# A change to a kernel

A Trainium2 kernel in Tile for eight cores. Each change is traced through the code before it is run; then its result is given, and at the end why.

## The reference

~~~python
import numpy as np
import jax
import jax.numpy as jnp
def _softmax(x, axis=-1):
    return jax.nn.softmax(x, axis=axis)
def _gelu(x):
    return jax.nn.gelu(x, approximate=True)
def _silu(x):
    return jax.nn.silu(x)
def _sigmoid(x):
    return jax.nn.sigmoid(x)
def _layernorm(x, axis=-1, eps=1e-05):
    m = jnp.mean(x, axis=axis, keepdims=True)
    v = jnp.var(x, axis=axis, keepdims=True)
    return (x - m) / jnp.sqrt(v + eps)
def _scatter_add(tgt, idx, src, axis=0):
    return tgt.at[idx].add(src)
def _segment_sum(src, seg, n):
    return jax.ops.segment_sum(src, seg, n)
kernel_name = 'mk_prb_d1_jaxref_r8_406f87'
def setup_float32(seed: int=0):
    np.random.seed(seed)
    _w = jnp.asarray
    def _L0_attn_setup():
        import jax, jax.numpy as jnp
        import numpy as np
        D_MODEL = 128
        H = 16
        BZ = 64
        key = jax.random.key(0)
        ks = jax.random.split(key, 9)
        B, N = (4, 512)
        s = 1.0 / np.sqrt(D_MODEL)
        x = jax.random.normal(ks[0], (B, N, D_MODEL), jnp.float32)
        Wq = jax.random.normal(ks[1], (D_MODEL, D_MODEL), jnp.float32) * s
        Wk = jax.random.normal(ks[2], (D_MODEL, D_MODEL), jnp.float32) * s
        Wv = jax.random.normal(ks[3], (D_MODEL, D_MODEL), jnp.float32) * s
        Wo = jax.random.normal(ks[4], (D_MODEL, D_MODEL), jnp.float32) * s
        bq = jax.random.normal(ks[5], (D_MODEL,), jnp.float32) * 0.01
        bk = jax.random.normal(ks[6], (D_MODEL,), jnp.float32) * 0.01
        bv = jax.random.normal(ks[7], (D_MODEL,), jnp.float32) * 0.01
        bo = jax.random.normal(ks[8], (D_MODEL,), jnp.float32) * 0.01
        return {'x': x, 'Wq': Wq, 'bq': bq, 'Wk': Wk, 'bk': bk, 'Wv': Wv, 'bv': bv, 'Wo': Wo, 'bo': bo}
    _L0_attn_in = _L0_attn_setup()
    def _L0_ffn_setup():
        import jax, jax.numpy as jnp
        import numpy as np
        BS, L, D = (4, 256, 128)
        H, E, K = (8, 16, 2)
        HD = D // H
        I = 512 // H
        key = jax.random.key(0)
        ks = jax.random.split(key, 10)
        s = lambda k, shp, fan: jax.random.normal(k, shp, jnp.float32) / np.sqrt(fan)
        return {'x': jax.random.normal(ks[0], (BS, L, D), jnp.float32), 'Wm': s(ks[1], (D, D), D), 'bm': jnp.zeros((D,), jnp.float32), 'expert_emb': jax.random.normal(ks[2], (HD, E), jnp.float32), 'W1': s(ks[3], (E, HD, I), HD), 'b1': jnp.zeros((E, I), jnp.float32), 'W2': s(ks[4], (E, I, HD), I), 'b2': jnp.zeros((E, HD), jnp.float32), 'Wo': s(ks[5], (D, D), D), 'bo': jnp.zeros((D,), jnp.float32)}
    _L0_ffn_in = _L0_ffn_setup()
    _d = {'L0_attn_x': _L0_attn_in['x'], 'L0_attn_Wq': _L0_attn_in['Wq'], 'L0_attn_bq': _L0_attn_in['bq'], 'L0_attn_Wk': _L0_attn_in['Wk'], 'L0_attn_bk': _L0_attn_in['bk'], 'L0_attn_Wv': _L0_attn_in['Wv'], 'L0_attn_bv': _L0_attn_in['bv'], 'L0_attn_Wo': _L0_attn_in['Wo'], 'L0_attn_bo': _L0_attn_in['bo'], 'L0_ffn_Wm': _L0_ffn_in['Wm'], 'L0_ffn_bm': _L0_ffn_in['bm'], 'L0_ffn_expert_emb': _L0_ffn_in['expert_emb'], 'L0_ffn_W1': _L0_ffn_in['W1'], 'L0_ffn_b1': _L0_ffn_in['b1'], 'L0_ffn_W2': _L0_ffn_in['W2'], 'L0_ffn_b2': _L0_ffn_in['b2'], 'L0_ffn_Wo': _L0_ffn_in['Wo'], 'L0_ffn_bo': _L0_ffn_in['bo']}
    _x0 = _d['L0_attn_x']
    _d['L0_attn_x'] = jax.random.normal(jax.random.fold_in(jax.random.key(0), 1), (16, 512, 128), dtype=_x0.dtype)
    del _x0
    return _d
def reference_float32(L0_attn_x, L0_attn_Wq, L0_attn_bq, L0_attn_Wk, L0_attn_bk, L0_attn_Wv, L0_attn_bv, L0_attn_Wo, L0_attn_bo, L0_ffn_Wm, L0_ffn_bm, L0_ffn_expert_emb, L0_ffn_W1, L0_ffn_b1, L0_ffn_W2, L0_ffn_b2, L0_ffn_Wo, L0_ffn_bo):
    def _L0_attn_ref(x, Wq, bq, Wk, bk, Wv, bv, Wo, bo):
        import jax, jax.numpy as jnp
        import numpy as np
        D_MODEL = 128
        H = 16
        BZ = 64
        B, N, _ = x.shape
        Dh = D_MODEL // H
        nb = N // BZ
        scale = 1.0 / jnp.sqrt(jnp.asarray(Dh, x.dtype))
        q = (x @ Wq + bq).reshape(B, N, H, Dh).transpose(0, 2, 1, 3)
        k = (x @ Wk + bk).reshape(B, N, H, Dh).transpose(0, 2, 1, 3)
        v = (x @ Wv + bv).reshape(B, N, H, Dh).transpose(0, 2, 1, 3)
        qb = q.reshape(B, H, nb, BZ, Dh)
        kb = k.reshape(B, H, nb, BZ, Dh)
        vb = v.reshape(B, H, nb, BZ, Dh)
        att0 = jnp.einsum('bhqd,bhkd->bhqk', qb[:, :, 0], k) * scale
        out0 = jnp.einsum('bhqk,bhkd->bhqd', jax.nn.softmax(att0, axis=-1), v)
        bi = jnp.arange(1, nb)
        widx = jnp.stack([bi, bi - 1, jnp.minimum(bi + 1, nb - 1)], axis=1)
        kw = kb[:, :, widx]
        vw = vb[:, :, widx]
        ones = jnp.ones_like(bi, dtype=bool)
        valid = jnp.stack([ones, ones, bi + 1 <= nb - 1], axis=1)
        att = jnp.einsum('bhnqd,bhnwkd->bhnqwk', qb[:, :, 1:], kw) * scale
        att = jnp.where(valid[None, None, :, None, :, None], att, -jnp.inf)
        p = jax.nn.softmax(att.reshape(B, H, nb - 1, BZ, 3 * BZ), axis=-1)
        p = p.reshape(B, H, nb - 1, BZ, 3, BZ)
        outw = jnp.einsum('bhnqwk,bhnwkd->bhnqd', p, vw)
        out = jnp.concatenate([out0[:, :, None], outw], axis=2)
        out = out.reshape(B, H, N, Dh).transpose(0, 2, 1, 3).reshape(B, N, D_MODEL)
        return out @ Wo + bo
    def _L0_ffn_ref(x, Wm, bm, expert_emb, W1, b1, W2, b2, Wo, bo):
        import jax, jax.numpy as jnp
        import numpy as np
        BS, L, D = (4, 256, 128)
        H, E, K = (8, 16, 2)
        HD = D // H
        I = 512 // H
        bs, L_, d = x.shape
        h = x @ Wm + bm
        t = h.reshape(bs * L_ * H, HD)
        logits = t @ expert_emb
        w = jax.nn.softmax(logits, axis=-1)
        topw, topi = jax.lax.top_k(w, K)
        hmid = jax.nn.gelu(jnp.einsum('td,edi->tei', t, W1) + b1, approximate=False)
        eo = jnp.einsum('tei,eio->teo', hmid, W2) + b2
        sel = jnp.take_along_axis(eo, topi[:, :, None], axis=1)
        comb = (sel * topw[:, :, None]).sum(axis=1)
        out = comb.reshape(bs, L_, d)
        return out @ Wo + bo
    x = L0_attn_x
    xn = _layernorm(x, axis=-1)
    x = x + _L0_attn_ref(xn, L0_attn_Wq, L0_attn_bq, L0_attn_Wk, L0_attn_bk, L0_attn_Wv, L0_attn_bv, L0_attn_Wo, L0_attn_bo) + _L0_ffn_ref(xn, L0_ffn_Wm, L0_ffn_bm, L0_ffn_expert_emb, L0_ffn_W1, L0_ffn_b1, L0_ffn_W2, L0_ffn_b2, L0_ffn_Wo, L0_ffn_bo)
    return x
_drawn_inputs = setup_float32
def setup_float32(seed=0):
    import zlib
    import numpy as np
    out = dict(_drawn_inputs(seed))
    spreads = {'L0_ffn_bm': (0.0, 0.1),
     'L0_ffn_b1': (0.0, 0.1),
     'L0_ffn_b2': (0.0, 0.1),
     'L0_ffn_bo': (0.0, 0.1)}
    factors = {'L0_attn_bq': 38.231, 'L0_attn_bk': 64.0, 'L0_attn_bv': 5.843, 'L0_attn_bo': 6.164}
    for name, (base, spread) in spreads.items():
        noise = np.random.default_rng([zlib.crc32(name.encode()), seed]).standard_normal(out[name].shape)
        drawn = base * np.exp(spread * noise) if base else spread * noise
        out[name] = jnp.asarray(drawn.astype(out[name].dtype))
    for name, factor in factors.items():
        out[name] = (out[name] * factor).astype(out[name].dtype)
    return out
def setup_inputs():
    return {k: jnp.asarray(v).astype(jnp.bfloat16) for k, v in setup_float32(0).items()}
def reference(**inputs):
    out = reference_float32(**{k: v.astype(jnp.float32) for k, v in inputs.items()})
    return jax.tree.map(lambda v: v.astype(jnp.bfloat16), out)
~~~

## The kernel

This version passes the check below. Parts that the changes do not touch are left out, as marked.

~~~python
import contextlib
import numpy as np
import ml_dtypes
import concourse.bass as bass
import concourse.tile as tile
from concourse import mybir
from concourse.libnrt import (
    PhysicalAddress,
    get_dma_mask_from_physical,
    logical_to_physical_core_id,
)
dt = mybir.dt
AF = mybir.ActivationFunctionType
OP = mybir.AluOpType
AX = mybir.AxisListType
ENG = mybir.EngineType
BF, F32 = dt.bfloat16, dt.float32
NB = 2
T = 512
NT = 4
NEG = -1.0e9
BOUND = 75.0
SCALE = 8.0 ** -0.5
EPS = 1e-5
def input_shard_spec():
    return {"L0_attn_x": (("core_a", "core_b", "hbm"), None, None)}
# ... lines 27 to 44 left out
    for gq in range(2):
# ... lines 46 to 49 left out
def kernel(tc, ins, outs):
    nc = tc.nc
    V, S, G, PE, SP = nc.vector, nc.scalar, nc.gpsimd, nc.tensor, nc.sync
    I = ins
# ... lines 54 to 57 left out
    ml_d = [nc.dram_tensor(f"ml_scratch{b}", [2, 2, 8, 4, T], BF) for b in range(NB)]
    mg_d = [nc.dram_tensor(f"mg_scratch{b}", [2, 2, 8, 4, T], BF) for b in range(NB)]
    t_d = [nc.dram_tensor(f"t_scratch{b}", [2, 16, 4, T], BF) for b in range(NB)]
    with contextlib.ExitStack() as st:
# ... lines 62 to 64 left out
        ps = psum.enter_context(tc.tile_pool(name="ps", bufs=1, space=bass.MemoryType.PSUM))
        def ct(shape, d, name):
            return const.tile(shape, d, name=name)
        def wt(shape, d, name, tag=None, bufs=1):
            return work.tile(shape, d, name=name, tag=tag, bufs=bufs) if tag else work.tile(shape, d, name=name)
        def big(name):
            return ps.tile([128, 1024], F32, name=name, tag="s", bufs=3)
        def bank1(shape, d, name):
            if late:
                return late[0].tile(shape, d, name=name, tag="o", bufs=2)
            return ps.tile(shape, d, name=name, tag="m", bufs=1)
        late = []
        class Bank:
            def __init__(self):
                self.first = None
            def mm(self, o, a, b, **kw):
                i = PE.matmul(o, a, b, start=self.first is None, stop=True, skip_group_check=True, **kw)
                if self.first is None:
                    self.first = i
                return i
# ... lines 85 to 97 left out
        SP.dma_start(out=x[0][:], in_=I["L0_attn_x"][0].rearrange("(p n) c -> p n c", n=NT))
        S.dma_start(out=cf[:], in_=cf_d[:, :])
        SP.dma_start(out=x[1][:], in_=I["L0_attn_x"][1].rearrange("(p n) c -> p n c", n=NT))
        SP.dma_start(out=wk[:], in_=I["L0_attn_Wk"][:, :])
        SP.dma_start(out=wq[:], in_=I["L0_attn_Wq"][:, :])
        SP.dma_start(out=wm[:], in_=I["L0_ffn_Wm"][:, :])
        SP.dma_start(out=cb[:], in_=cb_d[:, :])
        for gq in range(2):
# ... lines 106 to 109 left out
        SP.dma_start(out=bmc[:], in_=I["L0_ffn_bm"][:].unsqueeze(1))
        SP.dma_start(out=wv[:], in_=I["L0_attn_Wv"][:, :])
        SP.dma_start(out=emb[:], in_=I["L0_ffn_expert_emb"][:, :].unsqueeze(0).to_broadcast([8, 16, 16]))
# ... lines 113 to 116 left out
        G.dma_start(out=bqc[:], in_=I["L0_attn_bq"][:].unsqueeze(1))
# ... lines 118 to 136 left out
        SP.dma_start(out=b1r[:], in_=I["L0_ffn_b1"][:, :].unsqueeze(0).to_broadcast([8, 16, 64]))
        SP.dma_start(out=b2r[:], in_=I["L0_ffn_b2"][:, :].unsqueeze(0).to_broadcast([8, 16, 16]))
        SP.dma_start(out=w1c[:], in_=I["L0_ffn_W1"].rearrange("(eh e) d i -> (e d) eh i", eh=2))
# ... lines 140 to 144 left out
        SP.dma_start(out=woa[:], in_=I["L0_attn_Wo"][:, :])
        SP.dma_start(out=wof[:], in_=I["L0_ffn_Wo"][:, :])
        idf, hones, kmask = cf[:, 0:128], cf[:, 128:256], cf[:, 256:260]
        idb, bdm, rsel, hsel = cb[:, 0:128], cb[:, 128:256], cb[:, 256:288], cb[:, 288:296]
        xnT = [wt([128, T], BF, f"xnT{b}") for b in range(NB)]
# ... lines 150 to 161 left out
        def aggr(b):
            for n in range(NT):
                V.bn_aggr(out=mv[b][:, n, :], in_=stt_[b][:, n, :])
            S.activation(out=rstd[b][:], in_=mv[b][:, :, 1], func=AF.Ln, bias=eps[:])
            S.activation(out=rstd[b][:], in_=rstd[b][:], func=AF.Exp, scale=-0.5)
        def stats(b):
            for n in range(NT):
                V.bn_stats(out=stt_[b][:, n, :], in_=x[b][:, n, :])
            aggr(b)
# ... lines 171 to 177 left out
        def xpose(b):
            xp_[b] = bank1([128, T], F32, f"xp{b}")
            for n in range(NT):
                PE.transpose(xp_[b][:, 128 * n : 128 * n + 128], xn[b][:, n, :], idf)
        def xnt(b):
            V.tensor_copy(
                out=xnT[b][:].rearrange("c (p n) -> c n p", n=NT),
                in_=xp_[b][:].rearrange("c (n p) -> c n p", n=NT),
            )
        def xnt32(b, eng):
            (eng.copy if eng is S else eng.tensor_copy)(out=xnT32[b][:], in_=xp_[b][:])
        def first_qk():
            xp = [big("xp0_0"), big("xp0_1"), ps.tile([128, 128], F32, name="xp0_2", tag="o", bufs=1)]
# ... lines 191 to 202 left out
        def kproj(b):
            kp = bank1([128, T], F32, f"kp{b}")
            PE.matmul(kp[:], wk[:], xnT[b][:], start=True, stop=True)
            kp_[b] = kp[:].rearrange("c (p n) -> c p n", n=NT)
        def qproj(b):
            qp = bank1([128, T], F32, f"qp{b}")
            PE.matmul(qp[:], wq[:], xnT[b][:], start=True, stop=True)
            qp_[b] = qp[:].rearrange("c (m p n) -> c m p n", m=4, n=NT)
        ab = [wt([128, 2], F32, f"ab{b}") for b in range(NB)]
        def kevac(b):
            V.tensor_copy(out=kc[b][:].rearrange("c (p n) -> c p n", n=NT), in_=kp_[b])
        def kred(b):
            V.tensor_reduce(out=ab[b][:, 1:2], in_=kc[b][:], axis=AX.X, op=OP.max, apply_absolute_value=True)
# ... lines 216 to 222 left out
        def qred(b):
            o = qx[b][:].rearrange("c (m t) -> c m t", m=4)[:, :, 0:128]
            V.tensor_reduce(out=ab[b][:, 0:1], in_=o, axis=AX.XY, op=OP.max, apply_absolute_value=True)
        def kprod(b):
            abp = wt([128, 1], F32, f"abp{b}")
            V.tensor_tensor(out=abp[:], in0=ab[b][:, 0:1], in1=ab[b][:, 1:2], op=OP.mult)
            V.tensor_copy(
                out=qx[b][:].rearrange("p (m c) -> p m c", m=4)[:, 0:3, 128:192],
                in_=qx[b][:, 0:64].unsqueeze(1).to_broadcast([128, 3, 64]),
            )
            return abp
        def kbound(b, abp):
            bnd = bank1([128, 1], F32, f"bnd{b}")
            PE.matmul(bnd[:], hones, abp[:], start=True, stop=True)
            return bnd
        def kguard_a(b):
            return kbound(b, kprod(b))
        def kguard_b(b, bnd):
            V.tensor_scalar(out=okp[b][:], in0=bnd[:], scalar1=BOUND / SCALE, scalar2=None, op0=OP.is_le)
            kmo = wt([128, 4], F32, f"kmo{b}")
            V.tensor_scalar(out=kmo[:], in0=kmask, scalar1=okp[b][:], scalar2=None, op0=OP.mult)
            return kmo
# ... lines 245 to 252 left out
        def vproj(b, part, eng):
            vevac(b, part, eng, vmm(b, part))
        def vmm(b, part):
            n = 4 if part == 0 else 3
            vp = bank1([128, n * 128], F32, f"vp{b}_{part}")
            for i in range(n):
                o = 128 * i + 64 * part
                PE.matmul(vp[:, 128 * i : 128 * i + 128], xnT[b][:, o : o + 128], wv[:], start=True, stop=True)
            return vp
        def vevac(b, part, eng, vp):
            n = 4 if part == 0 else 3
            vv = vp[:].rearrange("p (i h d) -> p i h d", i=n, h=16)
            cp = eng.copy if eng is S else eng.tensor_copy
            if part == 0:
                cp(out=va[:, b, 0, :, :, 0:8], in_=vv)
            else:
                cp(out=va[0:64, b, 1, 1:4, :, 0:8], in_=vv[0:64])
                cp(out=va[64:128, b, 2, 1:4, :, 0:8], in_=vv[64:128])
        OT = [wt([128, T], BF, f"OT{b}") for b in range(NB)]
# ... lines 272 to 284 left out
            def edges(c0, c):
                mm(c0, kv[:, 192 * c : 192 * c + 128], 192 * (c + 1), 64, True, False)
                mm(c0, kv[:, 192 * c + 64 : 192 * c + 192], 192 * c + 64, 64, False, True)
# ... lines 288 to 298 left out
        WID = (384, 512)
        def exps(b, j, half, tl):
            res = []
            for i in range(2):
# ... lines 303 to 309 left out
        def pv(b, j, half, ps_, o, bank):
            pairs_ = ((1, 128),) if half == 0 else ((3, 128), (2, 256), (0, 384))
            edges_ = ((0, 0), (1, 256)) if half == 0 else ((2, 0),)
            for g in range(4):
                p = ps_[g // 2][:, g % 2]
# ... lines 315 to 321 left out
        def finish_group(b, j, o):
# ... lines 323 to 341 left out
            V.tensor_tensor(
                out=on[b][:].rearrange("p n (g j) d -> p n g j d", j=4)[:, :, :, j],
                in0=osb[:, :, :, 0:8], in1=rs[:].unsqueeze(3).to_broadcast([128, NT, 4, 8]), op=OP.mult,
            )
        def finish_batch(b, pool):
            otp = pool.tile([128, T], BF, name=f"otp{b}", tag="o", bufs=1 if pool is ps else 2)
            for n in range(NT):
                PE.transpose(otp[:, 128 * n : 128 * n + 128], on[b][:, n].rearrange("p h d -> p (h d)"), idb)
            V.tensor_copy(out=OT[b][:], in_=otp[:])
# ... lines 351 to 354 left out
        we = ct([128, 128], F32, "we")
        trep = wt([128, NB, 8, T], BF, "trep")
        mlr, mgr = {}, {}
        wop = ct([128, 2, 128], BF, "wop")
        mb = ct([128, 2, 2, 64], BF, "mb")
        b2p = ct([128, 2, 4, 32], BF, "b2p")
        cbs = ct([128, 128], F32, "cbs")
        xr = [wt([128, NT, 128], F32, f"xr{b}", "xn", 2) for b in range(NB)]
        ohT = [wt([128, 2, T], BF, f"ohT{b}") for b in range(NB)]
        gT = [wt([128, T], BF, f"gT{b}") for b in range(NB)]
        lp_, oh_, ml_, mg_, g_ = {}, {}, {}, {}, {}
        def wmt():
            G.tensor_tensor(
                out=bd[:], in0=bdm.rearrange("p (h e) -> p h e", h=8),
                in1=emb[:].unsqueeze(1).to_broadcast([128, 8, 16]), op=OP.mult,
            )
            w = big("wfold")
            wtp = w[:].bitcast(BF)[:, 0:128]
            PE.transpose(wtp, wm[:], idb)
            V.tensor_copy(out=wmT[:], in_=wtp)
            return w
# ... lines 376 to 381 left out
        def wemb():
            wep = bank1([128, 128], F32, "wep")
            PE.matmul(wep[:], wmT[:], bd2, start=True, stop=True)
            S.copy(out=we[:], in_=wep[:])
        def tproj(b, xin, eng, tp):
            PE.matmul(tp[:], wmp[:], xin, start=True, stop=True)
            tT = wt([128, T], BF, f"tT{b}", "tT", 1) if 0 else wt([128, T], BF, f"tT{b}")
            if eng is S:
                S.activation(out=tT[:], in_=tp[:], func=AF.Identity, bias=bm32[:])
            else:
                V.tensor_scalar(out=tT[:], in0=tp[:], scalar1=bm32[:], scalar2=None, op0=OP.add)
            SP.dma_start(out=t_d[b].ap().rearrange("g d h t -> (g d h) t"), in_=tT[:])
            for gq in range(2):
                SP.dma_start(
                    out=trep[:, b, 4 * gq : 4 * gq + 4].rearrange("p h t -> p (h t)"),
                    in_=t_d[b][gq].rearrange("d h t -> d (h t)").unsqueeze(0).to_broadcast([8, 16, 4 * T]),
                )
        NH = NT * 8
        def logits_mm(b, lp, ns=range(NT)):
            for n in ns:
                PE.matmul(lp[:, n], bmc[:].to_broadcast([128, 128]), bd2, start=True, stop=False)
                PE.matmul(lp[:, n], xnT32[b][:, 128 * n : 128 * n + 128], we[:], start=False, stop=True)
        def logits_evac(b, lp):
            L = wt([128, NH, 16], F32, f"L{b}", "L", 1)
            V.tensor_copy(out=L[:].rearrange("p a e -> p (a e)"), in_=lp.rearrange("p n c -> p (n c)"))
            lp_[b] = L[:]
        def bc(t):
            return t[:].unsqueeze(2).to_broadcast([128, NH, 16])
        mlr_, mgr_ = (
            [wt([128, 4, T], BF, f"{name}{i}") for i in range(n)] for name, n in (("mlr", 5), ("mgr", 8))
        )
        def top(b):
            L = lp_[b]
            m1, m2 = (wt([128, NH], F32, f"{n}{b}") for n in ("m1", "m2"))
            oh1, oh2 = (wt([128, NH, 16], BF, f"{n}{b}") for n in ("oh1", "oh2"))
            L2 = wt([128, NH, 16], F32, f"L2{b}", "L2", 1)
            D = wt([128, NH, 16], F32, f"D{b}", "D", 1)
            g2 = wt([128, NH], F32, f"g2{b}")
            ml = wt([128, NT, 2, 64], BF, f"ml{b}", "ml", 1)
            oh_[b], ml_[b] = (oh1, oh2), ml
            def low(k, eng):
                ohv = oh_[b][k][:].rearrange("p (n g h) e -> p n g e h", n=NT, g=2)
                mlv = ml[:].rearrange("p n k (g e h) -> p n k g e h", g=2, e=8)
                for gq in range(2):
                    eng.tensor_tensor(
                        out=mlv[:, :, k, gq], in0=ohv[:, :, gq, 0:8], in1=ohv[:, :, gq, 8:16], op=OP.add
                    )
            def second():
                V.scalar_tensor_tensor(
                    out=L2[:].rearrange("p a e -> p (a e)"), in0=oh1[:].rearrange("p a e -> p (a e)"), scalar=-1e30,
                    in1=L.rearrange("p a e -> p (a e)"), op0=OP.mult, op1=OP.add,
                )
                (V if b else G).tensor_tensor(out=D[:], in0=L2[:], in1=bc(m1), op=OP.subtract)
            def exps_():
                S.activation(out=D[:], in_=D[:], func=AF.Exp)
                S.activation(out=g2[:], in_=g2[:], func=AF.Exp)
            return {
                "m1": lambda: V.tensor_reduce(out=m1[:], in_=L, axis=AX.X, op=OP.max),
                "oh1": lambda: V.tensor_tensor(out=oh1[:], in0=L, in1=bc(m1), op=OP.is_equal),
                "second": second,
                "low0": lambda: low(0, V),
                "m2": lambda: V.tensor_reduce(out=m2[:], in_=L2[:], axis=AX.X, op=OP.max),
                "oh2": lambda: V.tensor_tensor(out=oh2[:], in0=L2[:], in1=bc(m2), op=OP.is_equal),
                "gap": lambda: V.tensor_tensor(out=g2[:], in0=m2[:], in1=m1[:], op=OP.subtract),
                "low1": lambda: low(1, V),
                "exps": exps_,
                "gates": lambda: gates(b, D, g2),
            }
        def replicate(b, dst, d, src, bufs):
            SP.dma_start(out=d[b].ap().rearrange("k g e h t -> (k g e h) t"), in_=src)
            for k in range(2):
                for gq in range(2):
                    t = dst[b, gq, k] = bufs[(4 * b + 2 * k + gq) % len(bufs)]
                    SP.dma_start(
                        out=t[:].rearrange("p h t -> p (h t)"),
                        in_=d[b][k, gq].rearrange("e h t -> e (h t)").unsqueeze(1).to_broadcast([8, 16, 4 * T]),
                    )
        def flip(tp, src, i):
            for n in range(NT):
                PE.transpose(tp[:, i, 128 * n : 128 * n + 128], src(n), idb)
        fl_ = {}
        def ml_pe(b):
            tp = fl_["ml", b] = bank1([128, 1, T], BF, f"mlp{b}")
            flip(tp, lambda n: ml_[b][:, n].rearrange("p k c -> p (k c)"), 0)
        def ml_flip(b):
            mlT = wt([128, T], BF, f"mlT{b}")
            tp = fl_["ml", b]
            V.tensor_copy(out=mlT[:], in_=tp[:, 0])
            replicate(b, mlr, ml_d, mlT[:], mlr_)
        def gates(b, D, g2):
            ssum, g1 = (wt([128, NH], F32, f"{n}{b}") for n in ("ssum", "g1"))
            V.tensor_reduce(out=ssum[:], in_=D[:], axis=AX.X, op=OP.add)
            V.tensor_scalar(out=ssum[:], in0=ssum[:], scalar1=1.0, scalar2=None, op0=OP.add)
            V.reciprocal(out=g1[:], in_=ssum[:])
            V.tensor_tensor(out=g2[:], in0=g2[:], in1=g1[:], op=OP.mult)
            mg = wt([128, NT, 2, 64], BF, f"mg{b}", "mg", 1)
            gsum = wt([128, NH, 16], BF, f"gsum{b}", "L" if b else "gsum", 1)
            gt2 = wt([128, NH, 16], BF, f"gt2{b}", "gt2", 1)
            for k, g in enumerate((g1, g2)):
                gv = g[:].rearrange("p (n g h) -> p n g h", n=NT, g=2)
                for gq in range(2):
                    sl = slice(32 * gq, 32 * gq + 32)
                    G.tensor_tensor(
                        out=mg[:, :, k, sl].rearrange("p n (e h) -> p n e h", e=8),
                        in0=ml_[b][:, :, k, sl].rearrange("p n (e h) -> p n e h", e=8),
                        in1=gv[:, :, gq].unsqueeze(2).to_broadcast([128, NT, 8, 4]), op=OP.mult,
                    )
            G.tensor_tensor(out=gsum[:], in0=oh_[b][0][:], in1=bc(g1), op=OP.mult)
            G.tensor_tensor(out=gt2[:], in0=oh_[b][1][:], in1=bc(g2), op=OP.mult)
            G.tensor_tensor(out=gsum[:], in0=gsum[:], in1=gt2[:], op=OP.add)
            mg_[b], g_[b] = mg, gsum
        def mg_pe(b):
            tp = fl_["mg", b] = bank1([128, 1, T], BF, f"mgp{b}")
            flip(tp, lambda n: mg_[b][:, n].rearrange("p k c -> p (k c)"), 0)
        def mg_flip(b):
            mgT = wt([128, T], BF, f"mgT{b}")
            tp = fl_["mg", b]
            V.tensor_copy(out=mgT[:], in_=tp[:, 0])
            replicate(b, mgr, mg_d, mgT[:], mgr_)
        def oh_pe(b):
            tp = fl_["oh", b] = bank1([128, 2, T], BF, f"ohp{b}")
            for k in range(2):
                flip(tp, lambda n: oh_[b][k][:, 8 * n : 8 * n + 8].rearrange("p h e -> p (h e)"), k)
        def oh_flip(b):
            V.tensor_copy(out=ohT[b][:], in_=fl_["oh", b][:])
        def g_flip(b):
            tp = bank1([128, 1, T], BF, f"gp{b}")
            flip(tp, lambda n: g_[b][:, 8 * n : 8 * n + 8].rearrange("p h e -> p (h e)"), 0)
            V.tensor_copy(out=gT[b][:], in_=tp[:, 0])
        def expert_weights():
            for v in range(2):
                for eh in range(2):
                    c0 = 260 + v * 4 + eh * 2
                    V.tensor_scalar(
                        out=mb[:, v, eh, :], in0=b1r[:], scalar1=cf[:, c0 : c0 + 1], scalar2=cf[:, c0 + 1 : c0 + 2],
                        op0=OP.mult, op1=OP.add,
                    )
        def expert_out():
            for gq in range(2):
                G.tensor_tensor(
                    out=b2p[:, gq, :, 0:16], in0=b2r[:].unsqueeze(1).to_broadcast([128, 4, 16]),
                    in1=hsel[:, 4 * gq : 4 * gq + 4].unsqueeze(2).to_broadcast([128, 4, 16]), op=OP.mult,
                )
            wp = bank1([128, 2, 128], F32, "wp")
            for gq in range(2):
                PE.matmul(wp[:, gq], cb[:, 296 + 128 * gq : 424 + 128 * gq], wof[:], start=True, stop=True)
            V.tensor_copy(out=wop[:], in_=wp[:])
        def residual():
            cbp = bank1([128, 128], F32, "cbp")
            PE.matmul(cbp[:], bvc[:].to_broadcast([128, 128]), woa[:], start=True, stop=False)
            PE.matmul(cbp[:], ones2[:], borow[:], start=False, stop=True)
            V.tensor_copy(out=cbs[:], in_=cbp[:])
            for b in range(NB):
                G.tensor_tensor(
                    out=xr[b][:], in0=x[b][:], in1=cbs[:].unsqueeze(1).to_broadcast([128, NT, 128]), op=OP.add,
                )
        attention_order = tc.manual_schedule(engines={ENG.PE, ENG.Activation, ENG.DVE})
        order = contextlib.ExitStack()
        order.enter_context(attention_order)
        stats(0)
        V.tensor_copy(out=bq32[:], in_=bqc[:])
        norm(0)
        first_qk()
# ... lines 545 to 557 left out
        S.copy(out=we[:], in_=w[:, 512:640])
        kmo0 = kguard_b(0, bnd)
        kmasked(0, kmo0, 0)
        V.tensor_copy(
            out=xnT[0][:].rearrange("c (p n) -> c n p", n=NT), in_=xt[:].rearrange("c (n p) -> c n p", n=NT)
        )
        tproj(0, xt[:], S, bank1([128, T], F32, "tp0"))
        lp0 = ps.tile([128, NT, 128], F32, name="lp0", tag="o", bufs=1)
        logits_mm(0, lp0, (0, 1))
# ... lines 567 to 572 left out
        W = {}
        flag = ct([1, 1], dt.int32, "flag")
        def put(k, f):
            def g():
                W[k] = f()
            return g
        def steps(b, *names):
            def f():
                for n in names:
                    W["top", b][n]()
            return f
        def okflag():
            V.tensor_scalar(
                out=flag[:], in0=W["okn"][:], scalar1=NB * 128 - 0.5, scalar2=None, op0=OP.is_ge
            )
        def okcount():
            okn = W["okn"] = bank1([1, 1], F32, "okn")
            for b in range(NB):
                PE.matmul(okn[:], okp[b][:], ones32[:], start=b == 0, stop=b == NB - 1)
        def logits(b, ns=range(NT)):
            if 0 in ns:
                W["lp", b] = bank1([128, NT, 128], F32, f"lp{b}")
            lp = W["lp", b]
            logits_mm(b, lp, ns)
            if NT - 1 in ns:
                lp_[b] = lp[:].rearrange("p n (h e) -> p (n h) e", e=16)
                W["top", b] = top(b)
        def km_(b, j, *e):
            return lambda: kmasked(b, W["kmo", b], j, *e)
        W["kmo", 0] = kmo0
        def levac():
            L = wt([128, NH, 16], F32, "L0", "L", 1)
            S.copy(out=L[:].rearrange("p a e -> p (a e)"), in_=lp0[:].rearrange("p n c -> p (n c)"))
            lp_[0] = L[:]
            W["top", 0] = top(0)
        pre = {
            0: [levac, lambda: vevac(0, 0, S, v0), lambda: vproj(0, 1, V)],
            1: [lambda: xpose(1)],
            2: [lambda: kproj(1)],
            3: [lambda: qproj(1)],
            5: [put("bnd", lambda: kbound(1, W["abp"]))],
            6: [put("v0", lambda: vmm(1, 0))],
            7: [put("v1", lambda: vmm(1, 1))],
            8: [okcount],
            10: [lambda: ml_pe(0)],
            11: [lambda: logits(1, (0, 1))],
            12: [lambda: logits(1, (2, 3))],
            15: [lambda: oh_pe(0)],
        }
        mid = {
            0: [km_(0, 2, V, G), km_(0, 3, V, G)],
            1: [lambda: xnt(1), lambda: xnt32(1, V)],
            2: [lambda: kevac(1), lambda: kred(1)],
            3: [lambda: qevac(1, V)],
            4: [steps(0, "m1", "oh1")],
            5: [put(("kmo", 1), lambda: kguard_b(1, W["bnd"])), km_(1, 0)],
            6: [steps(0, "second"), km_(1, 1, G, G), km_(1, 2, G, G), km_(1, 3, G, G), lambda: vevac(1, 0, S, W["v0"])],
            7: [lambda: vevac(1, 1, V, W["v1"])],
            8: [steps(0, "oh2", "gap", "low0", "low1"), okflag],
            10: [lambda: ml_flip(0)],
            11: [expert_weights],
            12: [steps(0, "exps"), steps(1, "m1")],
            13: [steps(1, "oh1"), steps(0, "gates")],
            15: [lambda: oh_flip(0)],
        }
        end = {
            3: [lambda: qred(1), put("abp", lambda: kprod(1))],
            7: [steps(0, "m2")],
            13: [steps(1, "second", "m2", "gap")],
            15: [steps(1, "exps"), lambda: mg_pe(0), lambda: mg_flip(0)],
        }
        groups = [(b, j) for b in range(NB) for j in range(4)]
        for i, (b, j) in enumerate(groups):
            o = ps.tile([128, 468], F32, name=f"o{b}_{j}", tag="o", bufs=1)
            bank = Bank()
            for half in range(2):
                h = 2 * i + half
                p = exps(b, j, half, cur)
                if h < 15:
                    cur = scores(*groups[(h + 1) // 2], (h + 1) % 2)
# ... lines 653 to 655 left out
                for f in mid.get(h, ()):
                    f()
            finish_group(b, j, o)
            for f in end.get(2 * i + 1, ()):
                f()
        safe = nc.values_load(
            flag[0:1, 0:1], engines=(ENG.PE, ENG.Activation, ENG.DVE, ENG.Pool, ENG.SP), min_val=0, max_val=1
        )
        order.close()
        def safe_attention(b):
            for j in range(4):
                V.tensor_scalar(
                    out=km[b][:, j, :], in0=kc[b][:], scalar1=kmask[:, j : j + 1], scalar2=None, op0=OP.mult
                )
            for m in range(4):
                mk = xnT32[0]
                V.memset(mk[:], -1e30)
                V.memset(mk[0:64, max(128 * m - 64, 0) : 128 * m + 128 if m else T], 0.0)
                V.memset(mk[64:128, 128 * m : min(128 * m + 192, T)], 0.0)
                for h in range(16):
                    g = h // 4
                    r = slice(32 * g, 32 * g + 32)
                    sp = pf.tile([128, T], F32, name=f"fs{b}_{m}_{h}", tag="pre", bufs=4)
                    PE.matmul(
                        sp[:, 0:T], qx[b][r, 192 * m : 192 * m + 128], km[b][r, h % 4, :], start=True, stop=True,
                        tile_position=(32 * g, 0),
                    )
                    sm = xnT32[1]
                    mx = wt([128, 1], F32, f"fx{b}_{m}_{h}", "fx", 2)
                    V.tensor_tensor(out=sm[:], in0=sp[:, 0:T], in1=mk[:], op=OP.add)
                    V.tensor_reduce(out=mx[:], in_=sm[:], axis=AX.X, op=OP.max)
                    V.tensor_scalar(out=mx[:], in0=mx[:], scalar1=-SCALE, scalar2=None, op0=OP.mult)
                    pm = wt([128, T], BF, f"fp{b}_{m}_{h}", "hid", 5)
                    S.activation(out=pm[:], in_=sm[:], func=AF.Exp, scale=SCALE, bias=mx[:])
                    pt = pf.tile([128, T], BF, name=f"ft{b}_{m}_{h}", tag="pre", bufs=4)
                    for i in range(4):
                        PE.transpose(pt[:, 128 * i : 128 * i + 128], pm[:, 128 * i : 128 * i + 128], idb)
                    ptb = wt([128, T], BF, f"fb{b}_{m}_{h}", "hid", 5)
                    V.tensor_copy(out=ptb[:], in_=pt[:])
                    fo = pf.tile([128, 9], F32, name=f"fo{b}_{m}_{h}", tag="o", bufs=2)
                    for i in range(4):
                        PE.matmul(
                            fo[:], ptb[:, 128 * i : 128 * i + 128], va[:, b, 0, i, h, :], start=i == 0, stop=i == 3
                        )
                    rs = wt([128, 1], F32, f"fr{b}_{m}_{h}", "fr", 2)
                    V.reciprocal(out=rs[:], in_=fo[:, 8:9])
                    V.tensor_scalar(
                        out=on[b][:, m, h, :], in0=fo[:, 0:8], scalar1=rs[:], scalar2=None, op0=OP.mult
                    )
        units = [(b, th, k) for b in range(NB) for th in range(2) for k in range(2)]
        NU = len(units)
        Z = {}
        zbuf = [wt([128, 8, 256], BF, f"z{i}") for i in range(4)]
        def make_z(i):
            b, th, k = units[i]
            z = Z[i] = zbuf[i % 4]
            ts = slice(256 * th, 256 * th + 256)
            for gq in range(2):
                (V if i in (1, 5) else G).tensor_tensor(
                    out=z[:, 4 * gq : 4 * gq + 4], in0=mlr[b, gq, k][:, :, ts],
                    in1=trep[:, b, 4 * gq : 4 * gq + 4, ts], op=OP.mult,
                )
        every = ct([128, 8, NB, T], BF, "every")
        ot = [ct([128, NT, 128], BF, f"ot{b}") for b in range(NB)]
        comb_, HID, GE, PRE = {}, {}, {}, {}
        def mask_mm(i):
            b, th, k = units[i]
            ts = slice(256 * th, 256 * th + 256)
            banks = [Bank() for _ in range(4)]
            pre = PRE[i] = [pf.tile([128, 512], F32, name=f"pre{i}_{g}", tag="pre", bufs=4) for g in range(4)]
            for v in range(2):
                for g in range(4):
                    banks[g].mm(
                        pre[g][:, 256 * v : 256 * v + 256],
                        mb[32 * g : 32 * g + 32, v].rearrange("p e i -> p (e i)"),
                        ohT[b][32 * g : 32 * g + 32, k, ts], tile_position=(32 * g, 0),
                    )
            return banks
        def w1_mm(i, g, banks):
            banks[g].mm(
                PRE[i][g][:], w1c[:].rearrange("p e i -> p (e i)"),
                Z[i][:, 2 * g : 2 * g + 2].rearrange("p h t -> p (h t)"),
            )
            h = HID[i, g] = wt([128, 512], BF, f"hid{i}_{g}", "hid", 5)
            S.activation(out=h[:], in_=PRE[i][g][:], func=AF.Gelu)
        def w2_mm(i, g):
            b, th, k = units[i]
            e = pf.tile([128, 512], F32, name=f"eo{i}_{g}", tag="eo", bufs=2)[:]
            PE.matmul(e, w2c[:].rearrange("p e o -> p (e o)"), HID[i, g][:], start=True, stop=True)
            t = GE[i, g] = wt([128, 2, 256], BF, f"ge{i}_{g}", "ge", 8)
            V.tensor_tensor(
                out=t[:], in0=e.rearrange("p (h t) -> p h t", h=2),
                in1=mgr[b, g // 2, k][:, 2 * (g % 2) : 2 * (g % 2) + 2, 256 * th : 256 * th + 256], op=OP.mult,
            )
        def comb_mm(i):
            b, th, k = units[i]
            if k == 0:
                comb_[b, th] = (pf.tile([128, 2, 256], F32, name=f"comb{b}_{th}", tag="o", bufs=2), Bank())
            comb, bank = comb_[b, th]
            if k == 0:
                for gq in range(2):
                    bank.mm(
                        comb[:, gq], b2p[:, gq].rearrange("p h o -> p (h o)"), gT[b][:, 256 * th : 256 * th + 256],
                    )
            for gq in range(2):
                for hl in range(4):
                    bank.mm(
                        comb[32 * hl : 32 * hl + 32, gq], rsel, GE[i, 2 * gq + hl // 2][:, hl % 2],
                        tile_position=(0, 32 * hl),
                    )
        def out_chunk(b, th):
            comb, _ = comb_[b, th]
            cs = wt([128, T], BF, f"cs{b}_{th}", "cs", 2)[:].rearrange("p (q t) -> p q t", q=2)
            S.copy(out=cs, in_=comb[:])
            fin = pf.tile([128, 2, 128], F32, name=f"fin{b}_{th}", tag="o", bufs=2)
            otv = OT[b][:].rearrange("c (p n) -> c n p", n=NT)
            for n in range(2):
                PE.matmul(fin[:, n], otv[:, 2 * th + n], woa[:], start=True, stop=False)
                for gq in range(2):
                    PE.matmul(
                        fin[:, n], cs[:, gq, 128 * n : 128 * n + 128], wop[:, gq], start=False, stop=gq == 1,
                    )
            sl = slice(2 * th, 2 * th + 2)
            V.tensor_tensor(out=ot[b][:, sl], in0=fin[:], in1=xr[b][:, sl], op=OP.add)
        psum.close()
        pf = st.enter_context(tc.tile_pool(name="pf", bufs=1, space=bass.MemoryType.PSUM))
        late.append(pf)
        sends = [(0, 0, 4), (1, 0, 2), (1, 2, 4)]
        with tc.collective(replica_groups=[list(range(8))], shared_outs=[every[:]], sems=len(sends)) as cc:
            def send(si):
                b, n0, n1 = sends[si]
                cols = slice(128 * n0, 128 * n1)
                ov = out[:, :, :].rearrange("(r b) (p n) c -> p b r (n c)", b=NB, n=NT)
                src = ot[b][:].rearrange("p n c -> p (n c)")[:, cols]
                for arm in tc.SwitchCoreId([ENG.Pool, ENG.SP], n=128):
                    r = arm.logical % 8
                    node = arm.logical - r
                    def phys(q):
                        return logical_to_physical_core_id(node + q, arm.node_id_4, trn_type="TRN2")
                    dst = phys(0)
                    if r:
                        pa = PhysicalAddress.from_phys(dst, node_id=arm.node_id_4)
                        cc.remote_dma(
                            every[:, r, b, cols], src, remote_sem=cc.sems[si],
                            pid=pa.pnc, routing_id=pa.rid, dma_engine_mask=get_dma_mask_from_physical(phys(r), dst),
                        )
                    else:
                        SP.dma_start(out=ov[:, b, 0, cols], in_=src)
                        if si == 0:
                            cc.wait_entry_barrier(synchronizes=[every[:]])
                        inc = sum(bin(get_dma_mask_from_physical(phys(q), dst)).count("1") for q in range(1, 8))
                        cc.wait_inc(cc.sems[si], inc, acquire=[every[:, :, b, cols]])
                        SP.dma_start(out=ov[:, b, 1:8, cols], in_=every[:, 1:8, b, cols])
            def experts():
                make_z(2)
                expert_out()
                banks = mask_mm(0)
                for g in range(4):
                    w1_mm(0, g, banks)
                for i in range(NU):
                    if i + 1 < NU:
                        banks = mask_mm(i + 1)
                    for g in range(4):
                        if i + 1 < NU:
                            w1_mm(i + 1, g, banks)
                        w2_mm(i, g)
                    if i == 0:
                        steps(1, "oh2", "low0", "low1", "gates")()
                        make_z(3)
                        g_flip(0)
                    elif i == 1:
                        ml_pe(1)
                        ml_flip(1)
                        mg_pe(1)
                        mg_flip(1)
                        tproj(1, xnT[1][:].rearrange("c (p n) -> c n p", n=NT), S, bank1([128, T], F32, "tp1"))
                        finish_batch(0, pf)
                        finish_batch(1, pf)
                        residual()
                    elif i == 2:
                        oh_pe(1)
                        oh_flip(1)
                        g_flip(1)
                    if i + 4 < NU:
                        if i + 4 == 5:
                            make_z(4)
                        if i + 4 > 4:
                            make_z(i + 4)
                    if i:
                        comb_mm(i - 1)
                        b, th, k = units[i - 1]
                        if k:
                            out_chunk(b, th)
                comb_mm(NU - 1)
                out_chunk(1, 1)
            for i in range(2):
                make_z(i)
            with tc.manual_schedule(engines={ENG.PE, ENG.Activation, ENG.DVE, ENG.Pool}):
                with tc.If(safe > 0, preferred_fallthrough_block=True) as guard:
                    experts()
                with guard.Else():
                    for b in range(NB):
                        safe_attention(b)
                    experts()
            for i in range(len(sends)):
                send(i)
~~~

## The check

Each version is built for the chip and then run in the instruction-level simulator with its race detector on. The run must end, and the outputs must be finite and agree with the reference within bounds. A version can fail by a data race, a semaphore race, a deadlock, NaN or inf, wrong values, a read of memory that it has not written, or a refusal by the build. The simulator fills memory that was never written with NaN and refuses most reads of bytes that still belong to an earlier tile. Tile gives a tile its slot at its first write; tiles of one tag take their slots in the order in which the code first writes them, while other ready work may be reordered; a deadlock over slots is found when the kernel is built. The race detector takes semaphore waits and drains, with what follows from them, as order. Queue order serves between TensorE's matmuls and transposes, except in the row-tile case below; on another engine it does not order a compute instruction's write after an earlier compute instruction's read, whatever the distance. It also counts as data races, when nothing orders them, two engines on one PSUM bank and 32-partition quadrant, reads included; two matmuls from different row tiles of one tiling mode into one bank and quadrant; and two Pool instructions in which different Q7 cores both read or both write the same 16 partitions, the cores being counted from each operand's start partition. A wait on an engine's compute instruction covers its earlier compute instructions. Most reads of SBUF or PSUM bytes last written under another tensor's name are refused, padding included.

## Change 1, to the kernel above

~~~diff
--- before.py
+++ after.py
@@ -362,7 +362,7 @@
         xr = [wt([128, NT, 128], F32, f"xr{b}", "xn", 2) for b in range(NB)]
         ohT = [wt([128, 2, T], BF, f"ohT{b}") for b in range(NB)]
         gT = [wt([128, T], BF, f"gT{b}") for b in range(NB)]
-        lp_, oh_, ml_, mg_, g_ = {}, {}, {}, {}, {}
+        lp_, oh_, ml_, mg_, g_, gs_ = {}, {}, {}, {}, {}, {}
         def wmt():
             G.tensor_tensor(
                 out=bd[:], in0=bdm.rearrange("p (h e) -> p h e", h=8),
@@ -447,9 +447,10 @@
                 "exps": exps_,
                 "gates": lambda: gates(b, D, g2),
             }
-        def replicate(b, dst, d, src, bufs):
+        def park(b, d, src):
             SP.dma_start(out=d[b].ap().rearrange("k g e h t -> (k g e h) t"), in_=src)
-            for k in range(2):
+        def spread(b, dst, d, bufs, ks_):
+            for k in ks_:
                 for gq in range(2):
                     t = dst[b, gq, k] = bufs[(4 * b + 2 * k + gq) % len(bufs)]
                     SP.dma_start(
@@ -467,7 +468,9 @@
             mlT = wt([128, T], BF, f"mlT{b}")
             tp = fl_["ml", b]
             V.tensor_copy(out=mlT[:], in_=tp[:, 0])
-            replicate(b, mlr, ml_d, mlT[:], mlr_)
+            park(b, ml_d, mlT[:])
+            if b == 0:
+                spread(0, mlr, ml_d, mlr_, (0, 1))
         def gates(b, D, g2):
             ssum, g1 = (wt([128, NH], F32, f"{n}{b}") for n in ("ssum", "g1"))
             V.tensor_reduce(out=ssum[:], in_=D[:], axis=AX.X, op=OP.add)
@@ -475,21 +478,24 @@
             V.reciprocal(out=g1[:], in_=ssum[:])
             V.tensor_tensor(out=g2[:], in0=g2[:], in1=g1[:], op=OP.mult)
             mg = wt([128, NT, 2, 64], BF, f"mg{b}", "mg", 1)
-            gsum = wt([128, NH, 16], BF, f"gsum{b}", "L" if b else "gsum", 1)
-            gt2 = wt([128, NH, 16], BF, f"gt2{b}", "gt2", 1)
             for k, g in enumerate((g1, g2)):
                 gv = g[:].rearrange("p (n g h) -> p n g h", n=NT, g=2)
                 for gq in range(2):
                     sl = slice(32 * gq, 32 * gq + 32)
-                    G.tensor_tensor(
+                    (V if b else G).tensor_tensor(
                         out=mg[:, :, k, sl].rearrange("p n (e h) -> p n e h", e=8),
                         in0=ml_[b][:, :, k, sl].rearrange("p n (e h) -> p n e h", e=8),
                         in1=gv[:, :, gq].unsqueeze(2).to_broadcast([128, NT, 8, 4]), op=OP.mult,
                     )
+            mg_[b], g_[b] = mg, (g1, g2)
+        def gate_sum(b):
+            g1, g2 = g_[b]
+            gsum = wt([128, NH, 16], BF, f"gsum{b}", "L" if b else "gsum", 1)
+            gt2 = wt([128, NH, 16], BF, f"gt2{b}", "gt2", 1)
             G.tensor_tensor(out=gsum[:], in0=oh_[b][0][:], in1=bc(g1), op=OP.mult)
             G.tensor_tensor(out=gt2[:], in0=oh_[b][1][:], in1=bc(g2), op=OP.mult)
             G.tensor_tensor(out=gsum[:], in0=gsum[:], in1=gt2[:], op=OP.add)
-            mg_[b], g_[b] = mg, gsum
+            gs_[b] = gsum
         def mg_pe(b):
             tp = fl_["mg", b] = bank1([128, 1, T], BF, f"mgp{b}")
             flip(tp, lambda n: mg_[b][:, n].rearrange("p k c -> p (k c)"), 0)
@@ -497,7 +503,9 @@
             mgT = wt([128, T], BF, f"mgT{b}")
             tp = fl_["mg", b]
             V.tensor_copy(out=mgT[:], in_=tp[:, 0])
-            replicate(b, mgr, mg_d, mgT[:], mgr_)
+            park(b, mg_d, mgT[:])
+            if b == 0:
+                spread(0, mgr, mg_d, mgr_, (0, 1))
         def oh_pe(b):
             tp = fl_["oh", b] = bank1([128, 2, T], BF, f"ohp{b}")
             for k in range(2):
@@ -506,7 +514,7 @@
             V.tensor_copy(out=ohT[b][:], in_=fl_["oh", b][:])
         def g_flip(b):
             tp = bank1([128, 1, T], BF, f"gp{b}")
-            flip(tp, lambda n: g_[b][:, 8 * n : 8 * n + 8].rearrange("p h e -> p (h e)"), 0)
+            flip(tp, lambda n: gs_[b][:, 8 * n : 8 * n + 8].rearrange("p h e -> p (h e)"), 0)
             V.tensor_copy(out=gT[b][:], in_=tp[:, 0])
         def expert_weights():
             for v in range(2):
@@ -535,7 +543,20 @@
                 G.tensor_tensor(
                     out=xr[b][:], in0=x[b][:], in1=cbs[:].unsqueeze(1).to_broadcast([128, NT, 128]), op=OP.add,
                 )
-        attention_order = tc.manual_schedule(engines={ENG.PE, ENG.Activation, ENG.DVE})
+        units = [(b, th, k) for b in range(NB) for th in range(2) for k in range(2)]
+        NU = len(units)
+        Z = {}
+        zbuf = [wt([128, 8, 256], BF, f"z{i}") for i in range(4)]
+        def make_z(i, gqs=(0, 1)):
+            b, th, k = units[i]
+            z = Z[i] = zbuf[i % 4]
+            ts = slice(256 * th, 256 * th + 256)
+            for gq in (gqs,) if isinstance(gqs, int) else gqs:
+                (V if (i, gq) in ((0, 1), (1, 1), (5, 1)) else G).tensor_tensor(
+                    out=z[:, 4 * gq : 4 * gq + 4], in0=mlr[b, gq, k][:, :, ts],
+                    in1=trep[:, b, 4 * gq : 4 * gq + 4, ts], op=OP.mult,
+                )
+        attention_order = tc.manual_schedule(engines={ENG.PE, ENG.Activation, ENG.DVE, ENG.Pool})
         order = contextlib.ExitStack()
         order.enter_context(attention_order)
         stats(0)
@@ -605,6 +626,8 @@
             S.copy(out=L[:].rearrange("p a e -> p (a e)"), in_=lp0[:].rearrange("p n c -> p (n c)"))
             lp_[0] = L[:]
             W["top", 0] = top(0)
+        def tproj1():
+            tproj(1, xnT[1][:].rearrange("c (p n) -> c n p", n=NT), V, bank1([128, T], F32, "tp1"))
         pre = {
             0: [levac, lambda: vevac(0, 0, S, v0), lambda: vproj(0, 1, V)],
             1: [lambda: xpose(1)],
@@ -614,10 +637,11 @@
             6: [put("v0", lambda: vmm(1, 0))],
             7: [put("v1", lambda: vmm(1, 1))],
             8: [okcount],
-            10: [lambda: ml_pe(0)],
+            9: [lambda: ml_pe(0)],
             11: [lambda: logits(1, (0, 1))],
             12: [lambda: logits(1, (2, 3))],
-            15: [lambda: oh_pe(0)],
+            14: [lambda: oh_pe(0)],
+            15: [lambda: mg_pe(0)],
         }
         mid = {
             0: [km_(0, 2, V, G), km_(0, 3, V, G)],
@@ -628,18 +652,26 @@
             5: [put(("kmo", 1), lambda: kguard_b(1, W["bnd"])), km_(1, 0)],
             6: [steps(0, "second"), km_(1, 1, G, G), km_(1, 2, G, G), km_(1, 3, G, G), lambda: vevac(1, 0, S, W["v0"])],
             7: [lambda: vevac(1, 1, V, W["v1"])],
-            8: [steps(0, "oh2", "gap", "low0", "low1"), okflag],
-            10: [lambda: ml_flip(0)],
+            8: [okflag, steps(0, "oh2", "gap", "low0", "low1")],
+            9: [lambda: ml_flip(0)],
+            10: [tproj1],
             11: [expert_weights],
             12: [steps(0, "exps"), steps(1, "m1")],
             13: [steps(1, "oh1"), steps(0, "gates")],
-            15: [lambda: oh_flip(0)],
+            14: [lambda: oh_flip(0)],
+            15: [lambda: mg_flip(0), lambda: make_z(0, 1)],
         }
         end = {
             3: [lambda: qred(1), put("abp", lambda: kprod(1))],
             7: [steps(0, "m2")],
-            13: [steps(1, "second", "m2", "gap")],
-            15: [steps(1, "exps"), lambda: mg_pe(0), lambda: mg_flip(0)],
+            13: [steps(1, "second", "m2", "gap"), lambda: make_z(0, 0)],
+            15: [
+                steps(1, "exps", "oh2", "low0", "low1"), lambda: ml_pe(1), lambda: ml_flip(1), lambda: make_z(1),
+                steps(1, "gates"), lambda: mg_pe(1), lambda: mg_flip(1), lambda: gate_sum(0),
+                lambda: make_z(2), lambda: make_z(3), lambda: spread(1, mlr, ml_d, mlr_, (0,)),
+                lambda: spread(1, mgr, mg_d, mgr_, (0,)), lambda: spread(1, mlr, ml_d, mlr_, (1,)),
+                lambda: spread(1, mgr, mg_d, mgr_, (1,)),
+            ],
         }
         groups = [(b, j) for b in range(NB) for j in range(4)]
         for i, (b, j) in enumerate(groups):
@@ -659,7 +691,7 @@
             for f in end.get(2 * i + 1, ()):
                 f()
         safe = nc.values_load(
-            flag[0:1, 0:1], engines=(ENG.PE, ENG.Activation, ENG.DVE, ENG.Pool, ENG.SP), min_val=0, max_val=1
+            flag[0:1, 0:1], engines=(ENG.PE, ENG.Activation, ENG.DVE, ENG.Pool), min_val=0, max_val=1
         )
         order.close()
         def safe_attention(b):
@@ -702,19 +734,6 @@
                     V.tensor_scalar(
                         out=on[b][:, m, h, :], in0=fo[:, 0:8], scalar1=rs[:], scalar2=None, op0=OP.mult
                     )
-        units = [(b, th, k) for b in range(NB) for th in range(2) for k in range(2)]
-        NU = len(units)
-        Z = {}
-        zbuf = [wt([128, 8, 256], BF, f"z{i}") for i in range(4)]
-        def make_z(i):
-            b, th, k = units[i]
-            z = Z[i] = zbuf[i % 4]
-            ts = slice(256 * th, 256 * th + 256)
-            for gq in range(2):
-                (V if i in (1, 5) else G).tensor_tensor(
-                    out=z[:, 4 * gq : 4 * gq + 4], in0=mlr[b, gq, k][:, :, ts],
-                    in1=trep[:, b, 4 * gq : 4 * gq + 4, ts], op=OP.mult,
-                )
         every = ct([128, 8, NB, T], BF, "every")
         ot = [ct([128, NT, 128], BF, f"ot{b}") for b in range(NB)]
         comb_, HID, GE, PRE = {}, {}, {}, {}
@@ -807,7 +826,6 @@
                         cc.wait_inc(cc.sems[si], inc, acquire=[every[:, :, b, cols]])
                         SP.dma_start(out=ov[:, b, 1:8, cols], in_=every[:, 1:8, b, cols])
             def experts():
-                make_z(2)
                 expert_out()
                 banks = mask_mm(0)
                 for g in range(4):
@@ -820,15 +838,9 @@
                             w1_mm(i + 1, g, banks)
                         w2_mm(i, g)
                     if i == 0:
-                        steps(1, "oh2", "low0", "low1", "gates")()
-                        make_z(3)
+                        gate_sum(1)
+                    elif i == 1:
                         g_flip(0)
-                    elif i == 1:
-                        ml_pe(1)
-                        ml_flip(1)
-                        mg_pe(1)
-                        mg_flip(1)
-                        tproj(1, xnT[1][:].rearrange("c (p n) -> c n p", n=NT), S, bank1([128, T], F32, "tp1"))
                         finish_batch(0, pf)
                         finish_batch(1, pf)
                         residual()
@@ -848,8 +860,6 @@
                             out_chunk(b, th)
                 comb_mm(NU - 1)
                 out_chunk(1, 1)
-            for i in range(2):
-                make_z(i)
             with tc.manual_schedule(engines={ENG.PE, ENG.Activation, ENG.DVE, ENG.Pool}):
                 with tc.If(safe > 0, preferred_fallthrough_block=True) as guard:
                     experts()
~~~

### Trace

1. Hunks in order.
 - `gs_` joins the dictionaries.
 - `replicate` splits into `park` (SBUF to DRAM scratch) and `spread` (DRAM to `mlr_`/`mgr_` buffers). `ml_flip` and `mg_flip` park always and spread only for b=0.
 - `gates` loses gsum/gt2 (tags "gsum", "L", "gt2") to the new `gate_sum`. For b=1 its mg products go to DVE.
 - `g_flip` reads `gs_`.
 - `units`, `Z`, `zbuf`, `make_z` move up; `make_z` gains a `gqs` argument and a per-half engine choice. The first manual schedule now includes Pool.
 - `tproj1` puts batch 1's projection in bank "m" with DVE evacuation.
 - The `pre`, `mid` and `end` tables are rearranged.
 - `values_load` drops SP.
 - `experts` loses batch 1's routing; the early `make_z` calls after it go.

2. Names first. `make_z` and `zbuf` use `mlr`, `trep` and `wt`, all defined before their new place. `isinstance(gqs, int)` makes `make_z(0, 0)` into halves (0,) and `make_z(0, 1)` into (1,), so unit 0's two halves cover z columns 0:4 and 4:8 of `zbuf[0]`. `make_z(1)`, `(2)`, `(3)` take the default pair. All eight halves of units 0 to 3 are written before `experts`. `tproj1` is defined before the table that names it. `W["top", 1]` is set in `logits` at h=12, before mid 12 uses it. This closes on `Z[i] = zbuf[i % 4]` and the table entries.

3. Can the single bank "m" (bufs=1) deadlock now that three engines plus Pool are in written order? Its tiles from h=8 on:
 - okn: written pre 8, read by `okflag`, now first in mid 8.
 - mlp0: written pre 9, read mid 9.
 - tp1: written and read in mid 10.
 - lp1: written pre 11 and 12; read by m1 (mid 12), oh1 (mid 13) and `second` (end 13).
 - ohp0: written pre 14, read mid 14.
 - mgp0: written pre 15, read mid 15.
 - mlp1, then mgp1: both in end 15, each flipped and then copied.

 Each tile's last reader is written before the next tile's first write, so every slot wait points backwards. The call of `pre` falls in the left-out lines 653 to 655; the printed tables are coherent with it running ahead of `mid` in the same trip. ohp0 is [128,2,512] bf16, 2048 bytes, exactly one bank.

4. Are the producers ready in the written order? `ml_pe(0)` needs low0 and low1 of mid 8; it moved from 10 to 9, still after. `oh_pe(0)` at 14 needs oh1 (mid 4) and oh2 (mid 8). `mg_pe(0)` at pre 15 needs `gates(0)` of mid 13. `gates(0)` needs exps of mid 12. For batch 1, `second`, `m2`, `gap` in end 13 precede exps, oh2, low0, low1 in end 15, then `gates(1)`. No value is read before it is made.

5. Does Pool under written order create a cycle? Its printed compute sequence is km parts (mid 0), D of `second(0)` and km parts (mid 6), mg0 products (mid 13), z0 half 0 (end 13), z1 half 0, gate_sum(0), z2, z3 (end 15). Each input comes from an instruction written earlier. `make_z(0,0)` waits for trep[:,0] and mlr 0 by DMA; those DMAs are on SP, outside the manual set, and their sources are mlT0 (mid 9) and tT0. Left-out Pool instructions (fixed, kmasked) cannot be checked, but a program whose dependencies all run backwards in the text stays acyclic when one more engine follows the text.

6. Slots of tags in SBUF.
 - "ml": ml0 is last read by `ml_pe(0)` and `gates(0)`; ml1 is first written in end 15.
 - "mg": mg0 is last read at pre 15, mg1 written after.
 - "gt2": gt20 lives wholly in `gate_sum(0)`, gt21 in `gate_sum(1)` inside `experts`.
 - "L": L0 is last read by `second(0)`; lp_[1] stays in PSUM, so gsum1 is its next tenant.
 - "D" and "L2" keep their order.

 No tenant's last read comes after the next tenant's first write. No tile grew, so no space sum is called for.

7. Could `spread(1, ...)` overwrite an mlr buffer still needed? Index is `(4 * b + 2 * k + gq) % len(bufs)` with 5 buffers. Batch 0: 0,1 for k=0 and 2,3 for k=1. Batch 1: 4,0 for k=0 and 1,2 for k=1. Units 0 and 2 read 0,1; units 1 and 3 read 2,3. The first batch 1 spread is written after `make_z(3)`, so the overwrite is a write after tracked reads on DVE and Pool, and Tile puts the waits. Had `ml_flip(1)` still spread, it would have preceded `make_z(1)`; `if b == 0:` prevents that. mgr has 8 buffers, batch 1 on 4 to 7, no reuse.

8. Is a DMA from scratch ordered after `park`? The Trainium skill's DMA page says queue order does not make a later DMA see an earlier one's write; a completion wait is needed. `ml_d[b]` is written as a whole by `park` and read in slices by `spread`; the read after write on one tensor is what Tile tracks, and other DMAs between them do not alter it. Batch 1's scratch is now written once, not once per branch.

9. New operands on DVE. `gates(1)` multiplies bf16 SBUF `ml` by an fp32 SBUF gate broadcast, three free dimensions [NT,8,4], both starting at partition 0. The vector-engine page warns of inputs starting in different quadrants; here they do not differ. `tproj1` on DVE reads PSUM [128,512] with `bm32[:]` as pointer scalar and writes bf16 to SBUF, legal. Its `xin` is the same `c n p` view of xnT[1], written in mid 1, so columns of trep[:,1] keep their n-major order, as `ts` expects.

10. The zbuf ring in `experts`: `make_z(4)` and `(5)` at i=1 come after `w1_mm(1)` (issued at i=0), so zbuf[0] and [1] have been read. `make_z(6)` at i=2 and `(7)` at i=3 follow `w1_mm(2)` and `w1_mm(3)`, issued at i=1 and i=2. Unit 5 half 0 moves to Pool; no value changes.

11. Gate sum: gs_[0] is made in end 15, flipped at i=1 before `comb_mm(0)` of the same trip reads gT[0]. gs_[1] is made at i=0, flipped at i=2, and gT[1] is first read by `comb_mm(4)` at i=5. In tag "o" (2 slots) at i=1: gp0, otp0, otp1, cbp pass through, each evacuated, then comb0_0 stays. At i=2 ohp1 and gp1 rotate through the other slot, then fin0_0. That closes.

12. SP without `safe`: is any SP instruction left inside the If? `experts` now holds expert_out, mask_mm, w1, w2, gate_sum, flips, finish_batch, residual, make_z, comb_mm and out_chunk, all PE, Activation, DVE or Pool. `safe_attention` has none either. SP's DMAs in `send` come after the guard and wait on `ot` or on the arrivals in `every`. How the builder joins branch semaphores for an engine outside the If is not printed; that remains the residual risk.

13. Pool pairs: all new Pool operands start at partition 0 and use 128 partitions, so each Q7 core stays on its own 16. PSUM is never touched by Pool.

14. Weighing: no fault followed from the printed lines. The riskiest new access is batch 1's spread into mlr buffers 0 to 2 while units 0 to 3 read them; it is closed by `lambda: make_z(2), lambda: make_z(3), lambda: spread(1, mlr, ml_d, mlr_, (0,))`. Next is the If without SP. The forecast is a pass.

Verdict before the run: it passes the check (chance of passing: 82 in 100).

### Result

The version passed the check.

## Why change 1 passed

A near version gave wrong values:

~~~text
AssertionError: relative error 2.634398e-01 > 2e-2
assert 0.26343976812009345 < 0.02
~~~

From that version to this one:

~~~diff
--- before.py
+++ after.py
@@ -448,7 +448,8 @@
                 "gates": lambda: gates(b, D, g2),
             }
-        def replicate(b, dst, d, src, bufs):
+        def park(b, d, src):
             SP.dma_start(out=d[b].ap().rearrange("k g e h t -> (k g e h) t"), in_=src)
-            for k in range(2):
+        def spread(b, dst, d, bufs, ks_):
+            for k in ks_:
                 for gq in range(2):
                     t = dst[b, gq, k] = bufs[(4 * b + 2 * k + gq) % len(bufs)]
@@ -468,5 +469,7 @@
             tp = fl_["ml", b]
             V.tensor_copy(out=mlT[:], in_=tp[:, 0])
-            replicate(b, mlr, ml_d, mlT[:], mlr_)
+            park(b, ml_d, mlT[:])
+            if b == 0:
+                spread(0, mlr, ml_d, mlr_, (0, 1))
         def gates(b, D, g2):
             ssum, g1 = (wt([128, NH], F32, f"{n}{b}") for n in ("ssum", "g1"))
@@ -501,5 +504,7 @@
             tp = fl_["mg", b]
             V.tensor_copy(out=mgT[:], in_=tp[:, 0])
-            replicate(b, mgr, mg_d, mgT[:], mgr_)
+            park(b, mg_d, mgT[:])
+            if b == 0:
+                spread(0, mgr, mg_d, mgr_, (0, 1))
         def oh_pe(b):
             tp = fl_["oh", b] = bank1([128, 2, T], BF, f"ohp{b}")
@@ -664,4 +669,7 @@
                 steps(1, "exps", "oh2", "low0", "low1"), lambda: ml_pe(1), lambda: ml_flip(1), lambda: make_z(1),
                 steps(1, "gates"), lambda: mg_pe(1), lambda: mg_flip(1), lambda: gate_sum(0),
+                lambda: make_z(2), lambda: make_z(3), lambda: spread(1, mlr, ml_d, mlr_, (0,)),
+                lambda: spread(1, mgr, mg_d, mgr_, (0,)), lambda: spread(1, mlr, ml_d, mlr_, (1,)),
+                lambda: spread(1, mgr, mg_d, mgr_, (1,)),
             ],
         }
@@ -819,5 +827,4 @@
                         SP.dma_start(out=ov[:, b, 1:8, cols], in_=every[:, 1:8, b, cols])
             def experts():
-                make_z(2)
                 expert_out()
                 banks = mask_mm(0)
@@ -832,5 +839,4 @@
                         w2_mm(i, g)
                     if i == 0:
-                        make_z(3)
                         gate_sum(1)
                     elif i == 1:
~~~

The place most easily broken is the five `mlr_` buffers. The index `(4 * b + 2 * k + gq) % len(bufs)` gives batch 0 buffers 0, 1 for k=0 and 2, 3 for k=1, and batch 1 buffers 4, 0 and then 1, 2. Tile makes a read see the last write before it in the text, so the rule, from the code and Tile's dependency tracking, is that every batch 0 read must be written ahead of batch 1's refill.

In the passing version `if b == 0:` leaves only `park` in `ml_flip(1)`, and `make_z(1)`, `make_z(2)` and `make_z(3)` all stand before `spread(1, mlr, ml_d, mlr_, (0,))`.

In the near version `ml_flip(1)` called `replicate`, which refilled 4, 0, 1 and 2 before `make_z(1)`, while `make_z(2)` and `make_z(3)` came later still, in `experts`. Unit 1 half 0 (buffer 2), both halves of unit 2 (0 and 1) and unit 3 half 0 (buffer 2) therefore took batch 1's expert masks. All accesses were ordered and finite, so only the comparison saw it: `relative error 2.634398e-01 > 2e-2`. The message names no buffer; the differing lines leave this as the cause.

The kernel before the change was protected because `ml_flip(1)` ran at `i == 1`, after `make_z(3)` at `i == 0`.

The trace in hindsight. The forecast was right, and step 7 decided it: it recounted the five-buffer ring and said of an unsplit flip "it would have preceded `make_z(1)`", which is the near version's order. The near version would also have put units 2 and 3 behind the refill, which step 7 leaves unsaid; step 14 names the two `make_z` calls that prevent it. Step 3 rested on the left-out lines for the call of `pre`, and step 5 on left-out Pool instructions; the pass settles both for the build and simulator, and also step 12's doubt about SP outside the If. The chip was not run.

To carry over. When reads of a shared buffer ring are moved relative to its refill, work out the modulo index for old and new tenants, and check that every read of the old contents is written before the refill. Tile orders the accesses as written, so a misplaced read gives wrong values and no race.
